# A change to a kernel

A Trainium2 kernel in raw Bass for eight cores. Each change is traced through the code before it is run; then its result is given, and at the end why.

## The kernel

This version passes the check below. Parts that the changes do not touch are left out, as marked.

~~~python
import math
import numpy as np
import ml_dtypes
import concourse.bass as bass
import concourse.mybir as mybir
from concourse.bass_utils import run_bass_kernel_spmd
F32 = mybir.dt.float32
BF16 = mybir.dt.bfloat16
I32 = mybir.dt.int32
AF = mybir.ActivationFunctionType
ALU = mybir.AluOpType
AX = mybir.AxisListType
S = 2048
DM = 2048
H = 16
NOPE = 128
RD = 64
VD = 128
QL = 768
KVL = 512
HID = 5632
NQ = 1024
NT = 16
SCALE = float(1.0 / math.sqrt(192.0))
LN_EPS = 1e-5
RMS_EPS = 1e-6
# ... lines 27 to 40 stand in the diff
C_LO = float(np.float64(2 * np.pi) - np.float64(C_HI) - np.float64(np.float32(C_MID)))
INV2PI = float(1.0 / (2 * np.pi))
LOG1E4_32 = float(np.log(10000.0) / 32.0)
class Count:
# ... lines 45 to 48 left out
    def up(self, *key, by=1):
        self.n += by
        self.table[(self.name,) + key] = self.n
        return self.h, by
    def dma(self, *key):
        return self.up(*key, by=16)
    def also(self, *key):
        self.table[(self.name,) + key] = self.n
    def at(self, *key):
        return self.h, self.table.get((self.name,) + key, 1)
    def now(self):
        return self.h, self.n
class Alloc:
# ... lines 62 to 72 left out
    def sb(self, name, shape, dt, side=None):
        return self.put(name, self.nc.sbuf_tensor("%s__%d" % (name, self.k), shape, dt, side=side))
    def ps(self, name, shape, dt=F32):
        return self.put(name, self.nc.psum_tensor("%s__%d" % (name, self.k), shape, dt))
    def free(self, *names):
        for name in sorted(names, key=lambda n: -self.order[n]):
            self.guards.pop(name).__exit__(None, None, None)
            self.order.pop(name)
class Mem:
    pass
def dram(nc):
    d = Mem()
    def inp(name, shape, dt=F32):
        return nc.dram_tensor(name, shape, dt, kind="ExternalInput").ap()
# ... lines 87 to 98 left out
    d.w_o = inp("w_o", [H * VD, DM])
# ... lines 100 to 104 left out
    d.s_down_b = inp("s_down_b", [128, DM])
    d.y_out = nc.dram_tensor("y", [NQ, DM], F32, kind="ExternalOutput").ap()
    d.x1_scr = nc.dram_tensor("x1_scr", [NQ, DM], F32, kind="Internal").ap()
    return d
def memory(nc):
    al, m = Alloc(nc), Mem()
# ... lines 111 to 118 stand in the diff
    m.epsln = sb("epsln", [128, 1], F32)
    m.epsrms = sb("epsrms", [128, 1], F32)
    m.sgate_c = sb("sgate_c", [128, NH], F32)
    m.sup_c = sb("sup_c", [128, NH], F32)
    m.pos = sb("pos", [128, NT], F32)
    m.second = sb("second", [128, 1], F32)
    m.invf = sb("invf", [128, 32], F32)
    m.invfr = sb("invfr", [128, 32], F32)
    m.st = [sb("st%d" % i, [128, 32], F32) for i in range(3)]
    m.st2 = [sb("st2%d" % i, [128, 32], F32) for i in range(2)]
    m.rs = [sb("rs%d" % i, [128, 8], F32) for i in range(2)]
# ... lines 130 to 145 stand in the diff
    m.cqT = at("cqT", [128, 6, NQ], BF16, 84)
    m.cos = at("cos", [128, NT, 32], F32, 96)
    m.sin = at("sin", [128, NT, 32], F32, 98)
    m.wcq = at("wcq", [128, 16, QL], BF16, 100)
    m.wq = [at("wq%d" % i, [128, 6, 1024], BF16, 100 + 12 * i) for i in range(3)]
    m.wuv = at("wuv", [128, 4, H * VD], BF16, 124)
    m.h = [at("h%d" % i, [128, DM], BF16, 164 + 4 * i) for i in range(2)]
    m.hT = [at("hT%d" % i, [128, 16, 128], BF16, 172 + 4 * i) for i in range(2)]
    m.gkv = at("gkv", [128, KVL], F32, 198)
    m.wkvr = at("wkvr", [128, 16, KVL + RD], BF16, 180)
    m.qa = at("qa", [128, 32, 32], F32, 152)
    m.qb = at("qb", [128, 32, 32], F32, 156)
    m.qr = [at("qr%d" % i, [128, H, 2, 32], BF16, 160 + 2 * i) for i in range(2)]
    m.qrs = [at("qrs%d" % i, [128, H, RD], BF16, 164 + 2 * i) for i in range(2)]
# ... lines 160 to 172 stand in the diff
    m.h2 = [at("h2%d" % i, [128, DM], BF16, (80, 196)[i]) for i in range(2)]
    m.gate = [at("gate%d" % i, [128, NQ], BF16, 80 + 2 * i) for i in range(2)]
    m.h2T = at("h2T", [128, 16, NQ], BF16, 84)
    m.ring = [at("ring%d" % i, [128, 2048], BF16, 116 + 4 * i if i < 5 else 192) for i in range(RING)]
    m.act = [at("act%d" % i, [128, NQ], BF16, 2 * i if i < 32 else 136 + 2 * (i - 32)) for i in range(NH)]
    m.sdbc = at("sdbc", [128, DM], F32, 160)
# ... lines 179 to 181 left out
    m.ps_v = [ps("ps_v%d" % i, [128, 512]) for i in range(2)]
    m.ps_cq = ps("ps_cq", [128, 1024])
    m.ps_t = ps("ps_t", [128, 8, 128], BF16)
    al.free("ps_t", "ps_cq", "ps_v1", "ps_v0", "ps_kv", "ps_h")
    m.ps_nq = ps("ps_nq", [128, 1024])
    m.ps_q = [ps("ps_q%d" % i, [128, 512]) for i in range(2)]
    m.ps_qp = ps("ps_qp", [128, 32, 32])
    m.ps_qt = ps("ps_qt", [64, 16, 128], BF16)
    al.free("ps_qt", "ps_qp")
# ... lines 191 to 201 stand in the diff
    m.ps_gate, m.ps_up = [], []
    for i in range(2):
        m.ps_gate.append(ps("ps_gate%d" % i, [128, 1024]))
        m.ps_up.append(ps("ps_up%d" % i, [128, 1024]))
    al.free("ps_gate0", "ps_gate1", "ps_up0", "ps_up1")
    m.ps_y = [ps("ps_y%d" % i, [128, 512]) for i in range(8)]
# ... lines 208 to 224 left out
        self.wo_in = [c("wo_in%d" % i) for i in range(16)]
# ... lines 226 to 239 left out
def head_of(u):
    return u // UNITS
def slot_of(u):
    return 0 if u % UNITS < 8 else 1
def block_of(u):
    return u % UNITS if u % UNITS < 8 else u % UNITS - 8
def first_of(u):
    return u % UNITS in (0, 8)
def last_of(u):
    return u % UNITS in (7, UNITS - 1)
def pass_of(u):
    return 2 * head_of(u) + slot_of(u)
def is_masked(u):
    return slot_of(u) == 0 or block_of(u) >= 8
# ... lines 254 to 266 stand in the diff
        e.dma_start(out=m.x[x_slot(n)][:, :], in_=src[(n % 8) * 128:(n % 8 + 1) * 128, :]).then_inc(*s.x_in[x_slot(n)].dma(n))
    rows(0)
    e.dma_start(out=m.pos[:, :], in_=d.pos).then_inc(*s.pos_in.dma("positions"))
    rows(1)
    e.dma_start(out=m.gkv[:, :], in_=d.g_kv_b).then_inc(*s.gkv_in.dma("g kv"))
    for n in range(2, NT):
# ... lines 273 to 277 left out
        if n == 5:
            for out_t, in_t in ((m.second[:, :], d.second), (m.gq[:, :], d.g_q_b),
                                (m.sgate_c[:, :], d.s_gate_t), (m.sup_c[:, :], d.s_up_t)):
                e.dma_start(out=out_t, in_=in_t).then_inc(*s.small.dma("constants"))
    for h in range(H):
        e.wait_ge(*s.dve.at("bound", h))
        e.dma_start(out=m.qpe[64:65, h, :], in_=m.bnd[h:h + 1, :]).then_inc(*s.bound_in.dma(h))
    sync_second(e, d, m, s)
def gpsimd_program(e, d, m, s):
# ... lines 287 to 293 left out
    for i in range(4):
        e.dma_start(out=m.wkvr[:, 4 * i:4 * i + 4, :], in_=d.w_kvr[:, 4 * i:4 * i + 4, :]).then_inc(*s.wkvr_in[i].dma("kvr"))
    e.wait_ge(*s.pe.at("kv", 0))
    for i in range(4):
        e.dma_start(out=m.wcq[:, 4 * i:4 * i + 4, :], in_=d.w_cq[:, 4 * i:4 * i + 4, :]).then_inc(*s.wcq_in[i].dma("cq"))
    e.wait_ge(*s.pe.at("kv", 5))
    e.dma_start(out=m.wuv[:, :, :], in_=d.w_uv).then_inc(*s.wuv_in.dma("uv"))
    e.wait_ge(*s.pe.at("projected", NT - 1))
    e.dma_start(out=m.wq[0][:, :, :], in_=d.w_uq_pe).then_inc(*s.wq_in[0].dma("pe"))
# ... lines 303 to 308 stand in the diff
        b = t % 2
        e.wait_ge(*s.dve.at("q products", t))
        if t >= 2:
            e.wait_ge(*s.pe.at("q turned", t - 2))
            e.wait_ge(*s.act.at("q pe squares", t - 2))
        e.tensor_tensor(m.qr[b][:, :, 0, :], qa[:, :, 0, :], qb[:, :, 1, :], ALU.subtract).then_inc(*pool.up("q lower", t))
        e.tensor_tensor(m.qr[b][:, :, 1, :], qa[:, :, 1, :], qb[:, :, 0, :], ALU.add).then_inc(*pool.up("q rotated", t))
# ... lines 316 to 348 stand in the diff
    def turn(n):
        t.wait_ge(*s.act.at("h", n))
        if n == 0:
# ... lines 352 to 355 left out
        for c in range(16):
            i = t.transpose(m.ps_h[:, c, :], m.h[n % 2][:, c * 128:(c + 1) * 128], m.iden[:, :])
            if c in (7, 15):
                i.then_inc(*pe.up("turned", n, c // 8))
# ... lines 360 to 384 left out
    def turn_kv(n):
# ... lines 386 to 389 left out
        elif n:
            t.wait_ge(*s.act.at("kvT", n - 1))
        for c in range(4):
            t.transpose(m.ps_t[:, c, :], m.kvn[n % 2][:, c * 128:(c + 1) * 128], m.iden[:, :])
        t.transpose(m.ps_t[0:64, 4, :], m.kvn[n % 2][:, KVL:KVL + RD], m.iden[:, :]).then_inc(*pe.up("kv turned", n))
# ... lines 395 to 400 left out
    def values(pair, part):
# ... lines 402 to 404 left out
        kc = 2 * pair + part
        for hg in range(4):
# ... lines 407 to 438 left out
    def rotated_part(n):
        if n:
            t.wait_ge(*s.dve.at("q products", n - 1))
        else:
            t.wait_ge(*s.wq_in[0].at("pe"))
            t.wait_ge(*s.dve.at("cqT", NT - 1))
# ... lines 445 to 449 left out
                             m.wq[0][:, c, half * 512:(half + 1) * 512], start=(c == 0), stop=(c == 5))
        i.then_inc(*pe.up("q pe", n))
    def turn_queries(n):
# ... lines 453 to 458 stand in the diff
        i.then_inc(*pe.up("q turned", n))
    def query_head(h):
        if h % 8 == 0:
            t.wait_ge(*s.wq_in[1 + h // 8].at("no", h // 8))
        for n in range(2):
            j = 2 * h + n
            if h < 8:
                if h:
                    t.wait_ge(*(s.act if n else s.dve).at("q", j - 2))
                elif n:
                    t.wait_ge(*s.dve.at("v", 62))
            elif h < 10:
                if h == 8:
                    t.wait_ge(*(s.act if n else s.dve).at("q", j - 2))
                else:
                    t.wait_ge(*s.dve.at("q products", 7))
            else:
                t.wait_ge(*(s.act if n else s.dve).at("q", j - 4))
            for c in range(6):
                i = t.matmul(m.ps_q[n if h < 8 else j % 4][:, :], m.wq[1 + h // 8][:, c, (h % 8) * 128:(h % 8 + 1) * 128],
                             m.cqT[:, c, n * 512:(n + 1) * 512], start=(c == 0), stop=(c == 5))
            i.then_inc(*pe.up("q", j))
# ... lines 481 to 498 stand in the diff
            t.wait_ge(*s.wuk_in[g % 2].at(g))
        for c in range(4):
            i = t.matmul(out, m.wuk[g % 2][:, c, (h % 4) * 128:(h % 4 + 1) * 128], m.kvT[:, c, n * 512:(n + 1) * 512],
# ... lines 502 to 534 stand in the diff
            if i % UNITS == 0:
# ... lines 536 to 543 stand in the diff
                     m.qpe[:, h, sl * 512 + a0:(sl + 1) * 512], start=False, stop=True).then_inc(*pe.up("scores", i))
# ... lines 545 to 577 stand in the diff
    v.memset(m.kpe[64:65, :], 1.0).then_inc(*dve.up("ones row"))
    after()
    v.memset(m.pick[:, 15:16], 1.0).then_inc(*dve.up("pick"))
    v.wait_ge(*s.pool.at("iota mask"))
    v.tensor_scalar(m.iden[:, :], m.idif[:, :], 0.0, None, ALU.is_equal).then_inc(*dve.up("identity"))
    v.wait_ge(*s.act.at("freq"))
    v.wait_ge(*s.pos_in.at("positions"))
    for n in range(NT):
        v.tensor_scalar(m.ta[:, n, :], m.invf[:, :], m.pos[:, n:n + 1], None, ALU.mult).then_inc(*dve.up("angle"))
    after()
    v.tensor_scalar(m.tk[:, :, :], m.ta[:, :, :], INV2PI, None, ALU.mult).then_inc(*dve.up("turns"))
# ... lines 589 to 592 left out
    for part in (C_HI, C_MID, C_LO):
        after()
        v.tensor_scalar(m.t1[:, :, :], m.tk[:, :, :], part, None, ALU.mult).then_inc(*dve.up("part"))
# ... lines 596 to 599 left out
    def stats(n):
# ... lines 601 to 609 left out
        v.reciprocal(st[:, 27:28], st[:, 26:27]).then_inc(*dve.up("rdev", n))
        after()
        v.tensor_scalar(st[:, 28:29], st[:, 24:25], st[:, 27:28], -1.0, ALU.mult, ALU.mult).then_inc(*dve.up("shift", n))
    def turned_left(n):
        v.wait_ge(*s.pe.at("turned", n, 0))
# ... lines 615 to 617 left out
    def kv_rows(n):
        rs = m.rs[n % 2]
        v.wait_ge(*s.act.at("kv dev", n))
        v.reciprocal(rs[:, 4:5], rs[:, 2:3]).then_inc(*dve.up("kv rdev", n))
        after()
        if n >= 2:
            v.wait_ge(*s.pe.at("kv turned", n - 2))
        v.scalar_tensor_tensor(m.kvn[n % 2][:, 0:KVL], kv_bank(m, n)[:, :], rs[:, 4:5], m.gkv[:, :],
                               ALU.mult, ALU.mult).then_inc(*dve.up("kv", n))
    def rotate_key(n):
        v.wait_ge(*(s.act.at("cq dev", n) if n >= 8 else s.pe.at("projected", n)))
        kr = m.ps_cq[:, QL:QL + RD].rearrange("p (two f) -> p two f", two=2)
        v.tensor_tensor(m.ra[:, 0:2, :], kr, m.cos[:, n, :].unsqueeze(1).to_broadcast([128, 2, 32]), ALU.mult).then_inc(*dve.up("k cos", n))
        v.tensor_tensor(m.ra[:, 2:4, :], kr, m.sin[:, n, :].unsqueeze(1).to_broadcast([128, 2, 32]), ALU.mult).then_inc(*dve.up("k sin", n))
        after()
        v.tensor_sub(m.kvn[n % 2][:, KVL:KVL + 32], m.ra[:, 0, :], m.ra[:, 3, :]).then_inc(*dve.up("k lower", n))
        v.tensor_add(m.kvn[n % 2][:, KVL + 32:KVL + 64], m.ra[:, 1, :], m.ra[:, 2, :]).then_inc(*dve.up("k rotated", n))
    def cq_rows(n):
        rs = m.rs[n % 2]
        v.reciprocal(rs[:, 5:6], rs[:, 3:4]).then_inc(*dve.up("cq rdev", n))
        after()
        if n >= 10:
            v.wait_ge(*s.pe.at("cq turned", n - 2))
        v.scalar_tensor_tensor(m.cqn[n % 2][:, :], m.ps_cq[:, 0:QL], rs[:, 5:6], m.gq[:, :],
                               ALU.mult, ALU.mult).then_inc(*dve.up("cq", n))
    def cq_columns(n):
        v.wait_ge(*s.pe.at("cq turned", n))
        v.tensor_copy(m.cqT[:, :, (n - 8) * 128:(n - 7) * 128], m.ps_t[:, 0:6, :]).then_inc(*dve.up("cqT", n))
# ... lines 646 to 652 stand in the diff
    v.wait_ge(*s.gkv_in.at("g kv"))
    v.wait_ge(*s.act.at("trig"))
    v.tensor_mul(m.tk[:, :, :], m.tk[:, :, :], m.t2[:, :, :]).then_inc(*dve.up("half sine"))
    after()
    v.tensor_scalar(m.tk[:, :, :], m.tk[:, :, :], 2.0, None, ALU.mult).then_inc(*dve.up("sine 2"))
    v.tensor_scalar(m.t2[:, :, :], m.t1[:, :, :], -2.0, 1.0, ALU.mult, ALU.add).then_inc(*dve.up("cosine 2"))
# ... lines 659 to 663 left out
    v.tensor_scalar(m.sin[:, :, :], m.t1[:, :, :], 2.0, None, ALU.mult).then_inc(*dve.up("sin"))
    v.tensor_scalar(m.cos[:, :, :], m.t2[:, :, :], -2.0, 1.0, ALU.mult, ALU.add).then_inc(*dve.up("cos"))
    for n in range(8):
# ... lines 667 to 672 left out
        if n == 7:
            v.wait_ge(*s.small.at("constants"))
            v.tensor_scalar(m.mask[64:128, :], m.mdif[64:128, :], 0.0, m.second[64:128, 0:1], ALU.mult, ALU.add).then_inc(*dve.up("mask"))
# ... lines 676 to 702 left out
    def query_sums(n):
        v.wait_ge(*s.act.at("q pe squares", n))
        v.reduce_sum(m.qsf[:, n % 2, :], m.qrs[n % 2][:, :, :], AX.X).then_inc(*dve.up("q pe sums of", n))
        after()
        v.tensor_copy(m.qs[:, n, :], m.qsf[:, n % 2, :]).then_inc(*dve.up("q pe sums", n))
# ... lines 708 to 713 stand in the diff
            v.wait_ge(*s.pool.at("q rotated", n - 1))
        v.tensor_tensor(m.qa[:, :, :], m.ps_qp[:, :, :], m.cos[:, 8 + n, :].unsqueeze(1).to_broadcast([128, 32, 32]),
                        ALU.mult).then_inc(*dve.up("q cos", n))
        v.tensor_tensor(m.qb[:, :, :], m.ps_qp[:, :, :], m.sin[:, 8 + n, :].unsqueeze(1).to_broadcast([128, 32, 32]),
                        ALU.mult).then_inc(*dve.up("q products", n))
# ... lines 719 to 730 stand in the diff
    def bound(h):
        k2, z, r, w = m.kmx[:, 16:17], m.kmx[:, 17:18], m.kmx[:, 18:19], m.kmx[:, 19:20]
# ... lines 733 to 738 stand in the diff
        after()
        v.scalar_tensor_tensor(w, k2, r, z, ALU.mult, ALU.add).then_inc(*dve.up("root", h))
# ... lines 741 to 776 stand in the diff
    copy(m.kvT[:, :, c0:c0 + 256].rearrange("p c (b k) -> p c b k", b=2)[:, :, :, off:off + 64],
         m.ps_t[:, 0:4, :].rearrange("p c (b k) -> p c b k", b=2)).then_inc(*count.up("kvT rows", n))
    copy(m.kpe[0:64, c0:c0 + 256].rearrange("p (b k) -> p b k", b=2)[:, :, off:off + 64],
         m.ps_t[0:64, 4, :].rearrange("p (b k) -> p b k", b=2)).then_inc(*count.up("kvT", n))
def scalar_program(a, d, m, s):
    act = s.act
    def after():
        a.wait_ge(*act.now())
# ... lines 785 to 788 left out
    def deviation(n):
        st = m.st[n % 3]
        a.wait_ge(*s.dve.at("var", n))
        a.activation(st[:, 26:27], st[:, 25:26], AF.Sqrt, bias=m.epsln[:, 0:1]).then_inc(*act.up("dev", n))
    def normalise(n):
        st = m.st[n % 3]
        a.wait_ge(*s.dve.at("shift", n))
        if n >= 2:
            a.wait_ge(*s.pe.at("turned", n - 2, 1))
        a.activation(m.h[n % 2][:, :], m.x[x_slot(n)][:, :], AF.Identity, bias=st[:, 28:29], scale=st[:, 27:28]).then_inc(*act.up("h", n))
    def turned_right(n):
        a.wait_ge(*s.pe.at("turned", n, 1))
        if n >= 2:
            a.wait_ge(*s.pe.at("projected", n - 2))
        a.activation(m.hT[n % 2][:, 8:16, :], m.ps_h[:, 8:16, :], AF.Copy).then_inc(*act.up("hT", n))
    def copy(out, in_):
        return a.activation(out, in_, AF.Copy)
    def kv_root(n):
        rs = m.rs[n % 2]
        a.wait_ge(*s.pe.at("kv", n))
        if n >= 2:
            a.wait_ge(*s.pe.at("kv turned", n - 2))
        a.activation(m.kvn[n % 2][:, 0:KVL], kv_bank(m, n)[:, :], AF.Square, accum_out=rs[:, 0:1]).then_inc(*act.up("kv squares", n))
        after()
        a.activation(rs[:, 2:3], rs[:, 0:1], AF.Sqrt, scale=1.0 / KVL, bias=m.epsrms[:, 0:1]).then_inc(*act.up("kv dev", n))
    def cq_root(n):
        rs = m.rs[n % 2]
        a.wait_ge(*s.pe.at("projected", n))
        if n >= 10:
            a.wait_ge(*s.pe.at("cq turned", n - 2))
        a.activation(m.cqn[n % 2][:, :], m.ps_cq[:, 0:QL], AF.Square, accum_out=rs[:, 1:2]).then_inc(*act.up("cq squares", n))
        after()
        a.activation(rs[:, 3:4], rs[:, 1:2], AF.Sqrt, scale=1.0 / QL, bias=m.epsrms[:, 0:1]).then_inc(*act.up("cq dev", n))
# ... lines 822 to 828 stand in the diff
    deviation(1)
    normalise(1)
    a.wait_ge(*s.dve.at("sine squared"))
    a.activation(m.t2[:, :, :], m.t1[:, :, :], AF.Sqrt, bias=1.0, scale=-1.0).then_inc(*act.up("trig"))
# ... lines 833 to 840 left out
    for n in range(8, NT):
# ... lines 842 to 851 left out
        if n + 2 < NT:
            normalise(n + 2)
        cq_root(n)
        if n >= 10:
            value_rows(j + 5)
# ... lines 857 to 862 stand in the diff
            a.wait_ge(*s.dve.at("q pe sums", n - 2))
        a.activation(m.qrs[n % 2][:, :, :], m.qr[n % 2][:, :, :, :].rearrange("p h two f -> p h (two f)"),
# ... lines 865 to 870 stand in the diff
        a.activation(m.q[:, h, 512:1024], m.ps_q[1 if h < 8 else (2 * h + 1) % 4][:, :], AF.Copy).then_inc(*act.up("q", 2 * h + 1))
        for n in (1, 0):
            if n:
                after()
            else:
                a.wait_ge(*s.dve.at("q", 2 * h))
            if h:
                a.wait_ge(*s.pe.at("q norms", h - 1, n))
            a.activation(m.qsq[n][:, :], m.q[:, h, n * 512:(n + 1) * 512], AF.Square).then_inc(*act.up("q squares", h, n))
    for n in range(8):
        if n:
            rotated_squares(n - 1)
        query_rows(n)
        if n:
            rotated_columns(n - 1)
# ... lines 886 to 903 stand in the diff
            a.wait_ge(*s.pe.at("scores", i))
            if i >= 4:
# ... lines 906 to 919 stand in the diff
            src = (d.wg if i % 2 == 0 else d.wu)[i // 2, :, :]
        else:
            src = d.wd[(i - 2 * NH) // 11, (i - 2 * NH) % 11, :, :]
        e.dma_start(out=m.stg[i % STG][:, :], in_=src).then_inc(*s.stg_in[i % STG].dma(i))
    for tt in range(8):
# ... lines 925 to 928 left out
        else:
            e.wait_ge(*s.pe.at("k", H - 1, 3))
        e.dma_start(out=m.x1t[b][:, :], in_=d.x_own[tt * 128:(tt + 1) * 128, :]).then_inc(*s.xr_in[b].dma("ln2", tt))
# ... lines 932 to 935 left out
def gpsimd_second(e, d, m, s):
    for tt in range(8):
        e.wait_ge(*s.dve.at("x1", tt, 3))
        e.dma_start(out=d.x1_scr[tt * 128:(tt + 1) * 128, :], in_=m.x1t[tt % 2][:, :]).then_inc(*s.x1_out[tt % 2].dma(tt))
    e.wait_ge(*s.pe.at("o", 7, 3))
    e.dma_start(out=m.sdbc[:, :], in_=d.s_down_b).then_inc(*s.s_down_in.dma("s_down"))
# ... lines 942 to 944 left out
    for ds in range(4):
        for tt in range(8):
            i = ds * 8 + tt
            b = i % 4
            if i >= 4:
                e.wait_ge(*s.dve.at("y", i - 4))
                e.dma_start(out=d.y_out[((i - 4) % 8) * 128:((i - 4) % 8 + 1) * 128, (i - 4) // 8 * 512:((i - 4) // 8 + 1) * 512],
                            in_=m.y1[b][:, :]).then_inc(*s.y_out[b].dma(i - 4))
            e.dma_start(out=m.x1r[b][:, :],
                        in_=d.x1_scr[tt * 128:(tt + 1) * 128, ds * 512:(ds + 1) * 512]).then_inc(*s.x1_in[b].dma(i))
    for i in range(28, 32):
        b = i % 4
        e.wait_ge(*s.dve.at("y", i))
        e.dma_start(out=d.y_out[(i % 8) * 128:(i % 8 + 1) * 128, 1536:2048], in_=m.y1[b][:, :]).then_inc(*s.y_out[b].dma(i))
# ... lines 959 to 965 stand in the diff
        t.wait_ge(*s.act.at("ln2 h", tt))
        if tt:
            t.wait_ge(*s.dve.at("h2T", tt - 1))
            t.wait_ge(*s.act.at("h2T", tt - 1))
        for c in range(16):
# ... lines 971 to 988 stand in the diff
        g = 2 * hc + which
        pp = (m.ps_up if which else m.ps_gate)[hc % 2]
# ... lines 991 to 997 left out
    for which in range(2):
# ... lines 999 to 1004 left out
        for which in range(2):
# ... lines 1006 to 1014 left out
    for ds in range(4):
# ... lines 1016 to 1025 left out
        for tt in range(8):
            if ds:
                t.wait_ge(*s.dve.at("y", (ds - 1) * 8 + tt))
# ... lines 1029 to 1045 left out
        for tt in range(8):
            part(9, 11, tt).then_inc(*pe.up("y", ds * 8 + tt))
        pe.also("used", g0 + 9)
        pe.also("used", g0 + 10)
def vector_second(v, d, m, s):
# ... lines 1051 to 1056 left out
    for tt in range(8):
        b = tt % 2
        st = m.st2[b]
        for ds in range(4):
            v.wait_ge(*s.pe.at("o", tt, ds))
            if ds == 0:
                v.wait_ge(*s.xr_in[b].at("ln2", tt))
            xp = m.x1t[b][:, ds * 512:(ds + 1) * 512]
# ... lines 1065 to 1070 stand in the diff
            h2t_left(v, m, s, tt - 1)
        if tt < AHEAD:
            cast(tt)
        v.wait_ge(*s.act.at("ln2 dev", tt))
        v.reciprocal(st[:, 27:28], st[:, 26:27]).then_inc(*dve.up("ln2 rdev", tt))
        v.wait_ge(*dve.now())
        v.tensor_scalar(st[:, 28:29], st[:, 24:25], st[:, 27:28], -1.0, ALU.mult, ALU.mult).then_inc(*dve.up("ln2 shift", tt))
    h2t_left(v, m, s, 7)
    for hc in range(NH):
# ... lines 1080 to 1083 left out
        v.scalar_tensor_tensor(m.act[hc][:, :], m.ps_up[hc % 2][:, :], m.sup_c[:, hc:hc + 1], m.gate[hc % 2][:, :],
                               ALU.mult, ALU.mult).then_inc(*dve.up("act", hc))
    v.wait_ge(*s.s_down_in.at("s_down"))
    for ds in range(4):
# ... lines 1088 to 1091 left out
        for tt in range(8):
# ... lines 1093 to 1097 left out
            v.tensor_mul(m.y1[b][:, :], m.ps_y[tt][:, :], m.sdbc[:, ds * 512:(ds + 1) * 512]).then_inc(*dve.up("scaled", i))
# ... lines 1099 to 1101 left out
def h2t_left(v, m, s, tt):
    v.wait_ge(*s.pe.at("h2 turned", tt, 0))
    v.tensor_copy(m.h2T[:, 0:8, tt * 128:(tt + 1) * 128], m.ps_t2[:, 0:8, :]).then_inc(*s.dve.up("h2T", tt))
def scalar_second(a, d, m, s):
    act = s.act
    def h2t_right(tt):
        a.wait_ge(*s.pe.at("h2 turned", tt, 1))
        a.activation(m.h2T[:, 8:16, tt * 128:(tt + 1) * 128], m.ps_t2[:, 8:16, :], AF.Copy).then_inc(*act.up("h2T", tt))
    for tt in range(8):
# ... lines 1111 to 1113 left out
        a.activation(st[:, 26:27], st[:, 25:26], AF.Sqrt, bias=m.epsln[:, 0:1]).then_inc(*act.up("ln2 dev", tt))
# ... lines 1115 to 1150 left out
def kernel(**inputs):
# ... lines 1152 to 1180 left out
    for core in range(8):
# ... lines 1182 to 1192 left out
    for core in range(8):
        b, rows = sels[core]
        y[b][rows] = np.asarray(res.results[core]["y"], dtype=np.float32)
    return y
~~~

## The check

Each version is built for the chip and then run in the instruction-level simulator with its race detector on. The run must end, and the outputs must be finite and agree with the reference within bounds. A version can fail by a data race, a semaphore race, a deadlock, NaN or inf, wrong values, a read of memory that it has not written, or a refusal by the build. The simulator fills memory that was never written with NaN and refuses most reads of bytes that still belong to an earlier tile.

## Change 1, to the kernel above

~~~diff
--- before.py
+++ after.py
@@ -27,14 +27,15 @@
 MAGIC = 8388608.0
 NH = HID // 128
 TOP = 229344
-BASE = TOP - 200 * 1024
+BASE = TOP - 201 * 1024
 STG = 3
 RING = 6
 AHEAD = 4
 UNITS = 24
 NU = H * UNITS
-KRING = 4
-LOOK = 3
+KRING = 3
+LOOK = 2
+VP = VD + 2
 ROOT_BITS = float(0x1FBD1DF5)
 C_HI = 6.28125
 C_MID = float(np.float32(2 * np.pi - C_HI))
@@ -111,8 +112,8 @@
     m.al = al
     sb, ps = al.sb, al.ps
     def at(name, shape, dt, kb):
-        return nc.alloc_sbuf_tensor_at(name, shape, dt, offset=BASE + int(kb * 1024))
-    m.ones_mat = sb("ones_mat", [128, 128], BF16)
+        return nc.alloc_sbuf_tensor_at(name, shape, dt, offset=BASE + int((kb if kb < 64 else kb + 1) * 1024))
+    m.ones_16 = sb("ones_16", [64, 16], BF16)
     m.iden = sb("iden", [128, 128], BF16)
     m.pick = sb("pick", [128, 143], BF16)
     m.mask = sb("mask", [128, 64], BF16)
@@ -130,16 +131,17 @@
     m.qs = sb("qs", [128, 8, 16], BF16)
     m.qsf = sb("qsf", [128, 2, 16], F32)
     m.kmx = sb("kmx", [16, 32], F32)
-    m.ra = sb("ra", [128, 4, 32], F32)
+    m.rec = [sb("rec%d" % i, [128, 2], F32) for i in range(2)]
     m.bnd = sb("bnd", [16, NQ], BF16)
-    m.kvn = [sb("kvn%d" % i, [128, KVL + RD], BF16) for i in range(2)]
+    m.kvn = [sb("kvn0", [128, KVL + RD], BF16), at("kvn1", [128, KVL + RD], BF16, 162.5)]
+    m.ra = at("ra", [128, 4, 32], F32, 162)
     m.x = [at("x%d" % i, [128, DM], F32, 8 * i if i < 4 else 140 + 8 * (i - 4)) for i in range(6)]
     m.ta, m.tk, m.t1, m.t2 = [at("trig%d" % i, [128, NT, 32], F32, 32 + 2 * i) for i in range(4)]
     m.cqn = [at("cqn%d" % i, [128, QL], BF16, 156 + 1.5 * i) for i in range(2)]
     m.gq = at("gq", [128, QL], F32, 159)
     m.idif = at("idif", [128, 128], F32, 46)
     m.mdif = at("mdif", [128, 64], F32, 46.5)
-    m.v = at("v", [128, H, 16, VD], BF16, 0)
+    m.v = at("v", [128, H, 16, VP], BF16, 0)
     m.wo_sb = at("wo_sb", [128, 16, DM], BF16, 0)
     m.kvT = at("kvT", [128, 4, S], BF16, 64)
     m.kpe = at("kpe", [65, S], BF16, 80)
@@ -160,13 +162,14 @@
     m.qsq = [at("qsq%d" % i, [128, 512], BF16, 96 + 2 * i) for i in range(2)]
     m.q = at("q", [128, H, NQ], BF16, 136)
     m.qpe = at("qpe", [65, H, NQ], BF16, 168)
-    m.kno = [at("kno%d" % i, [128, S], BF16, 84 + 4 * i) for i in range(KRING)]
-    m.p = [at("p%d" % i, [128, 512], BF16, 108 + i) for i in range(4)]
-    m.rec = [at("rec%d" % i, [128, 512], F32, 112 + 2 * i) for i in range(2)]
-    m.ksq = at("ksq", [128, S], BF16, 116)
-    m.kpe_sq = at("kpe_sq", [64, S], BF16, 120)
+    m.kno = [at("kno%d" % i, [128, S], BF16, 108 + 4 * i) for i in range(KRING)]
+    m.p = [at("p%d" % i, [128, 512], BF16, 84 + i) for i in range(4)]
+    m.cn = [at("cn%d" % i, [128, 2, 128], BF16, 92 + 0.5 * i) for i in range(2)]
+    m.ksq = at("ksq", [128, S], BF16, 120)
+    m.kpe_sq = at("kpe_sq", [64, S], BF16, 196)
     m.wuk = [at("wuk%d" % i, [128, 4, 512], BF16, 100 + 4 * i) for i in range(2)]
-    m.qn = at("qn", [16, NQ], F32, 132)
+    m.qn = [at("qn%d" % i, [16, NQ], F32, (132, 88)[i]) for i in range(2)]
+    m.wo_last = at("wo_last", [128, DM], BF16, 192)
     m.x1t = [at("x1t%d" % i, [128, DM], F32, 64 + 8 * i) for i in range(2)]
     m.x1r = [at("x1r%d" % i, [128, 512], F32, 64 + 2 * i) for i in range(4)]
     m.y1 = [at("y1%d" % i, [128, 512], F32, 72 + 2 * i) for i in range(4)]
@@ -191,11 +194,11 @@
     m.ps_q += [ps("ps_q%d" % i, [128, 512]) for i in (2, 3)]
     m.ps_k = [ps("ps_k%d" % i, [128, 512]) for i in range(2)]
     al.free("ps_k1", "ps_k0", "ps_q3", "ps_q2", "ps_q1", "ps_q0", "ps_nq")
+    m.ps_x = [None, [ps("ps_x1%d" % i, [128, 512]) for i in range(2)]]
     m.ps_s = [ps("ps_s%d" % i, [128, 512]) for i in range(3)]
-    m.ps_cx = [ps("ps_cx%d" % i, [128, 512]) for i in range(2)]
-    m.ps_sm = [ps("ps_sm%d" % i, [128, 512]) for i in range(2)]
+    m.ps_x[0] = [ps("ps_x0%d" % i, [128, 512]) for i in range(2)]
     m.ps_f = ps("ps_f", [128, 512])
-    al.free("ps_f", "ps_sm1", "ps_sm0", "ps_cx1", "ps_cx0", "ps_s2", "ps_s1", "ps_s0")
+    al.free("ps_f", "ps_x01", "ps_x00", "ps_s2", "ps_s1", "ps_s0", "ps_x11", "ps_x10")
     m.ps_o = [ps("ps_o%d" % i, [128, 512]) for i in range(6)]
     m.ps_t2 = ps("ps_t2", [128, 16, 128], BF16)
     al.free("ps_t2", *["ps_o%d" % i for i in range(6)])
@@ -254,13 +257,24 @@
 def start_of(u):
     return 64 * (block_of(u) % 8) if is_masked(u) else 0
 def key_step(u):
+    h, r = head_of(u), u % UNITS
+    return (h + LOOK, {5: 0, 7: 1, 21: 2, 23: 3}[r]) if h < H - LOOK and r in (5, 7, 21, 23) else None
+def norm_step(u):
+    h, r = head_of(u), u % UNITS
+    if r in (9, 11) and h < H - LOOK:
+        return h + LOOK, (r - 9) // 2
+    return (h - 1 + LOOK, 2 + r // 2) if r in (1, 3) and 1 <= h <= H - LOOK else None
+def ctx_done(u):
     r = u % UNITS
-    return r // 2 if head_of(u) < H - LOOK and r in (1, 3, 5, 7) else None
-def norm_step(u):
-    r = u % UNITS
-    return (r - 10) // 2 if head_of(u) < H - LOOK and r in (10, 12, 14, 16) else None
-def key_count(s, h, n):
-    return s.act if n % 2 or h >= LOOK else s.dve
+    return 4 * head_of(u) + (3, 7, 19, 23).index(r) if r in (3, 7, 19, 23) else None
+def ctx_turn(u):
+    return ctx_done(u - 2) if u >= 2 else None
+def ctx_bank(m, k):
+    return m.ps_x[k // 2 % 2][k % 2]
+def ctx_rows(m, k):
+    return ctx_bank(m, k)[:, 0:2 * (VD + 1)].rearrange("p (c f) -> p c f", c=2)
+def ctx_columns(m, k):
+    return ctx_bank(m, k)[:, 260:388].bitcast(BF16)
 def sync_program(e, d, m, s):
     def rows(n):
         src = d.x_oth if n < 8 else d.x_own
@@ -303,6 +317,7 @@
     e.dma_start(out=m.wq[1][:, :, :], in_=d.w_uq_no[0, :, :, :]).then_inc(*s.wq_in[1].dma("no", 0))
     e.wait_ge(*s.pe.at("v", 63))
     e.dma_start(out=m.wq[2][:, :, :], in_=d.w_uq_no[1, :, :, :]).then_inc(*s.wq_in[2].dma("no", 1))
+    e.memset(m.v[:, :, :, VD:VP], 1.0).then_inc(*pool.up("ones column"))
     qa = m.qa[:, :, :].rearrange("p (h two) f -> p h two f", two=2)
     qb = m.qb[:, :, :].rearrange("p (h two) f -> p h two f", two=2)
     for t in range(8):
@@ -316,33 +331,27 @@
     e.wait_ge(*s.pe.at("q pe", 7))
     for g in range(2):
         e.dma_start(out=m.wuk[g][:, :, :], in_=d.w_uk[g, :, :, :]).then_inc(*s.wuk_in[g].dma(g))
-    def key_squares(h, n):
-        e.wait_ge(*key_count(s, h, n).at("k", h, n))
-        if h:
-            e.wait_ge(*s.pe.at("k norms", h - 1, n))
-        sl = slice(n * 512, (n + 1) * 512)
-        e.tensor_tensor(m.ksq[:, sl], m.kno[h % KRING][:, sl], m.kno[h % KRING][:, sl], ALU.mult).then_inc(*pool.up("k squares", h, n))
-    for h in range(LOOK):
-        for n in range(4):
-            key_squares(h, n)
-    for i in range(NU + 2):
-        if i < NU and is_masked(i):
+    for i in range(NU):
+        if is_masked(i):
             a0 = start_of(i)
+            if a0 % 128:
+                if i >= 4:
+                    e.wait_ge(*s.pe.at("values", i - 4))
+                e.memset(m.p[i % 4][:, a0 - 64:a0], 0.0).then_inc(*pool.up("left of the diagonal", i))
             e.wait_ge(*s.act.at("exp", i))
             e.tensor_tensor(m.p[i % 4][:, a0:a0 + 64], m.p[i % 4][:, a0:a0 + 64], m.mask[:, :], ALU.mult).then_inc(*pool.up("masked", i))
-        if i >= 4 and key_step(i - 4) is not None:
-            key_squares(head_of(i - 4) + LOOK, key_step(i - 4))
-        if i >= 2 and (i - 2) % UNITS == 20:
-            h = head_of(i - 2)
+        h = head_of(i)
+        if i % UNITS == 10:
             if h:
                 e.wait_ge(*s.pe.at("values", h * UNITS - 1))
                 e.dma_start(out=m.wo_sb[:, h - 1, :], in_=d.w_o[(h - 1) * 128:h * 128, :]).then_inc(*s.wo_in[h - 1].dma("o"))
-            if h in (3 - LOOK, 7 - LOOK):
-                g = 2 if h == 3 - LOOK else 3
+            if h == H - 1:
+                e.wait_ge(*s.pe.at("scores", 14 * UNITS - 1))
+                e.dma_start(out=m.wo_last[:, :], in_=d.w_o[h * 128:(h + 1) * 128, :]).then_inc(*s.wo_in[h].dma("o"))
+            if h in (4 - LOOK, 8 - LOOK):
+                g = 2 if h == 4 - LOOK else 3
                 e.wait_ge(*s.pe.at("k", 4 * g - 5, 3))
                 e.dma_start(out=m.wuk[g % 2][:, :, :], in_=d.w_uk[g, :, :, :]).then_inc(*s.wuk_in[g % 2].dma(g))
-    e.wait_ge(*s.pe.at("values", NU - 1))
-    e.dma_start(out=m.wo_sb[:, H - 1, :], in_=d.w_o[(H - 1) * 128:H * 128, :]).then_inc(*s.wo_in[H - 1].dma("o"))
     gpsimd_second(e, d, m, s)
 def tensor_program(t, d, m, s):
     pe = s.pe
@@ -453,6 +462,8 @@
         t.wait_ge(*s.pool.at("q rotated", n))
         if n:
             t.wait_ge(*s.act.at("q pe", n - 1))
+        else:
+            t.wait_ge(*s.dve.at("k pe max", 1))
         rows = m.qr[n % 2][:, :, :, :].rearrange("p h two f -> p h (two f)")
         for h in range(H):
             i = t.transpose(m.ps_qt[:, h, :], rows[:, h, :], m.iden[:, :])
@@ -481,18 +492,31 @@
     def query_norms(h):
         for n in range(2):
             t.wait_ge(*s.act.at("q squares", h, n))
+            if h == 0:
+                t.wait_ge(*s.dve.at("k pe max", 0))
+            elif h == 8:
+                t.wait_ge(*s.act.at("q length", 0))
             t.matmul(m.ps_nq[:, n * 512:(n + 1) * 512], m.pick[:, 15 - h:143 - h], m.qsq[n][:, :],
-                     start=(h == 0), stop=(h == H - 1)).then_inc(*pe.up("q norms", h, n))
+                     start=(h % 8 == 0), stop=(h % 8 == 7)).then_inc(*pe.up("q norms", h, n))
+    def rotated_norms():
+        t.wait_ge(*s.dve.at("q pe sums", 7))
+        for n in range(8):
+            t.matmul(m.ps_nq[0:16, n * 128:(n + 1) * 128], m.qs[:, n, :], m.iden[:, :], start=False, stop=False)
+    def rotated_key_norms():
+        t.wait_ge(*s.act.at("k pe squares"))
+        after = m.ps_qt[0:16, :, :].rearrange("p h f -> p (h f)").bitcast(F32)
+        for n in range(4):
+            out = (m.ps_nq[0:16, :] if n < 2 else after)[:, n % 2 * 512:(n % 2 + 1) * 512]
+            t.matmul(out, m.ones_16[:, :], m.kpe_sq[:, n * 512:(n + 1) * 512], start=True, stop=True).then_inc(*pe.up("k pe norms", n))
     for n in range(8):
         rotated_part(n)
+        if n == 0:
+            rotated_key_norms()
         query_head(n)
         if n:
             query_norms(n - 1)
             turn_queries(n - 1)
     turn_queries(7)
-    for h in range(8, H):
-        query_head(h)
-        query_norms(h - 1)
     def project_keys(h, n, out):
         g = h // 4
         if h % 4 == 0 and n == 0:
@@ -502,33 +526,33 @@
                          start=(c == 0), stop=(c == 3))
         i.then_inc(*pe.up("k", h, n))
     def key_norms(h, n, out):
-        t.wait_ge(*s.pool.at("k squares", h, n))
-        t.wait_ge(*s.act.at("k pe squares"))
-        sl = slice(n * 512, (n + 1) * 512)
-        t.matmul(out, m.pick[:, 15 - h:143 - h], m.ksq[:, sl], start=True, stop=False)
-        t.matmul(out, m.pick[0:64, 15 - h:143 - h], m.kpe_sq[:, sl], start=False, stop=True).then_inc(*pe.up("k norms", h, n))
-    def first_keys(h):
-        for n in range(4):
-            j = 4 * h + n
-            if j == 0:
-                t.wait_ge(*s.act.at("q pe", 7))
-            if j >= 2:
-                t.wait_ge(*key_count(s, (j - 2) // 4, j % 2).at("k", (j - 2) // 4, (j - 2) % 4))
-            project_keys(h, n, m.ps_k[j % 2][:, :])
-    def first_norms(h):
-        for n in range(4):
-            if h:
-                t.wait_ge(*s.dve.at("k max", h - 1, n))
-            key_norms(h, n, m.ps_q[n][:, :])
-    first_keys(0)
-    t.wait_ge(*s.dve.at("q pe sums", 7))
-    for n in range(8):
-        t.matmul(m.ps_nq[0:16, n * 128:(n + 1) * 128], m.qs[:, n, :], m.iden[:, :], start=False, stop=False)
+        t.wait_ge(*s.dve.at("k squares", h, n))
+        t.matmul(out, m.pick[:, 15 - h:143 - h], m.ksq[:, n * 512:(n + 1) * 512], start=True, stop=True).then_inc(*pe.up("k norms", h, n))
+    def first_norms(j):
+        if j:
+            t.wait_ge(*s.dve.at("k max", (j - 1) // 4, (j - 1) % 4))
+        key_norms(j // 4, j % 4, m.ps_k[1][:, :])
+    for h in range(8, H):
+        j = h - 8
+        query_head(h)
+        if h == 8:
+            rotated_norms()
+        query_norms(h - 1)
+        if j:
+            t.wait_ge(*s.act.at("k", (j - 1) // 4, (j - 1) % 4))
+        else:
+            t.wait_ge(*s.act.at("q pe", 7))
+        project_keys(j // 4, j % 4, m.ps_k[0][:, :])
+        if j:
+            first_norms(j - 1)
+    rotated_norms()
     query_norms(H - 1)
-    for h in range(1, LOOK):
-        first_keys(h)
-        first_norms(h - 1)
-    first_norms(LOOK - 1)
+    first_norms(7)
+    def turn_context(k):
+        t.wait_ge(*s.dve.at("ctx rows", k))
+        for c in range(2):
+            i = t.transpose(ctx_columns(m, k)[:, c * 128:(c + 1) * 128], m.cn[k % 2][:, c, :], m.iden[:, :])
+        i.then_inc(*pe.up("ctx turned", k))
     for i in range(NU + 2):
         if i < NU:
             h, sl, kc, a0 = head_of(i), slot_of(i), block_of(i), start_of(i)
@@ -536,8 +560,10 @@
                 t.wait_ge(*s.bound_in.at(h))
             if i >= 3:
                 t.wait_ge(*s.act.at("exp", i - 3))
-            elif i == 2:
-                t.wait_ge(*s.dve.at("k max", LOOK - 1, 3))
+            elif i < 2:
+                t.wait_ge(*(s.act if i else s.dve).at("q", 28 + i))
+            else:
+                t.wait_ge(*s.dve.at("q", 30))
             t.matmul(m.ps_s[i % 3][:, a0:512], m.kno[h % KRING][:, kc * 128:(kc + 1) * 128],
                      m.q[:, h, sl * 512 + a0:(sl + 1) * 512], start=True, stop=False)
             t.matmul(m.ps_s[i % 3][:, a0:512], m.kpe[:, kc * 128:(kc + 1) * 128],
@@ -545,33 +571,39 @@
         if i < 2:
             continue
         u = i - 2
-        h, kc, a0, b = head_of(u), block_of(u), start_of(u), pass_of(u) % 2
-        hk, n = h + LOOK, key_step(u)
-        if n is not None:
-            if n:
+        h, kc, p = head_of(u), block_of(u), pass_of(u)
+        if key_step(u) is not None:
+            hk, n = key_step(u)
+            if n % 2:
                 t.wait_ge(*s.act.at("k", hk, n - 1))
-            elif h:
+            elif n:
+                t.wait_ge(*s.dve.at("k max", hk, 1))
+            else:
                 t.wait_ge(*s.dve.at("k max", hk - 1, 3))
             project_keys(hk, n, m.ps_f[:, :])
-        n = norm_step(u)
-        if n is not None:
-            if n:
-                t.wait_ge(*s.dve.at("k max", hk, n - 1))
-            else:
-                t.wait_ge(*s.act.at("k", hk, 3))
+        if norm_step(u) is not None:
+            hk, n = norm_step(u)
+            t.wait_ge(*(s.dve.at("k max", hk, n - 1) if n % 2 else s.act.at("k", hk, n + 1)))
             key_norms(hk, n, m.ps_f[:, :])
-        t.wait_ge(*(s.pool.at("masked", u) if is_masked(u) else s.act.at("exp", u)))
-        if first_of(u) and pass_of(u) >= 2:
-            t.wait_ge(*s.dve.at("ctx", pass_of(u) - 2))
-        t.matmul(m.ps_cx[b][:, a0:512], m.v[:, h, kc, :], m.p[u % 4][:, a0:512], start=first_of(u), stop=last_of(u))
-        t.matmul(m.ps_sm[b][:, a0:512], m.ones_mat[:, :], m.p[u % 4][:, a0:512], start=first_of(u),
-                 stop=last_of(u)).then_inc(*pe.up("values", u))
+        if ctx_turn(u) is not None:
+            turn_context(ctx_turn(u))
+        first = start_of(u) // 128
+        for c in range(3, first - 1, -1):
+            if c == 3:
+                t.wait_ge(*s.act.at("exp", u))
+            if c == first and is_masked(u):
+                t.wait_ge(*s.pool.at("masked", u))
+            if kc == 0 and c % 2 and p >= 2:
+                t.wait_ge(*s.dve.at("ctx", 2 * (p - 2) + c // 2))
+            i2 = t.matmul(ctx_rows(m, 2 * p + c // 2)[:, c % 2, :], m.p[u % 4][:, c * 128:(c + 1) * 128], m.v[:, h, kc, 0:VD + 1],
+                          start=(kc == 0 and c % 2 == 1), stop=(kc == 8 * slot_of(u) + 2 * c + 1))
+        i2.then_inc(*pe.up("values", u))
     tensor_second(t, d, m, s)
 def vector_program(v, d, m, s):
     dve = s.dve
     def after():
         v.wait_ge(*dve.now())
-    v.memset(m.ones_mat[:, :], 1.0).then_inc(*dve.up("ones"))
+    v.memset(m.ones_16[:, :], 1.0).then_inc(*dve.up("ones"))
     v.memset(m.pick[:, :], 0.0).then_inc(*dve.up("zeros"))
     v.memset(m.epsln[:, :], LN_EPS).then_inc(*dve.up("eps"))
     v.memset(m.epsrms[:, :], RMS_EPS).then_inc(*dve.up("eps"))
@@ -646,7 +678,7 @@
     def value_rows(n):
         kc, hg = n // 4, n % 4
         v.wait_ge(*s.pe.at("v", n))
-        v.tensor_copy(m.v[:, hg * 4:(hg + 1) * 4, kc, :], m.ps_v[0][:, :].rearrange("p (h f) -> p h f", h=4)).then_inc(*dve.up("v", n))
+        v.tensor_copy(m.v[:, hg * 4:(hg + 1) * 4, kc, 0:VD], m.ps_v[0][:, :].rearrange("p (h f) -> p h f", h=4)).then_inc(*dve.up("v", n))
     stats(0)
     turned_left(0)
     stats(1)
@@ -708,6 +740,13 @@
     def query_rows(h):
         v.wait_ge(*s.pe.at("q", 2 * h))
         v.tensor_copy(m.q[:, h, 0:512], m.ps_q[0 if h < 8 else (2 * h) % 4][:, :]).then_inc(*dve.up("q", 2 * h))
+    def rotated_key_max():
+        for i in range(2):
+            ps = m.ps_qt[0:16, :, :].rearrange("p h f -> p (h f)").bitcast(F32) if i else m.ps_nq[0:16, :]
+            v.wait_ge(*s.pe.at("k pe norms", 2 * i + 1))
+            v.reduce_max(m.kmx[:, 20 + i:21 + i], ps, AX.X).then_inc(*dve.up("k pe max", i))
+        after()
+        v.reduce_max(m.kmx[:, 22:23], m.kmx[:, 20:22], AX.X).then_inc(*dve.up("k pe max of all"))
     for n in range(8):
         v.wait_ge(*s.pe.at("q pe", n))
         if n:
@@ -719,12 +758,15 @@
         query_rows(n)
         if n:
             query_sums(n - 1)
+        else:
+            rotated_key_max()
     query_sums(7)
-    for h in range(8, H):
-        query_rows(h)
-    def key_rows(h, n, ps):
-        v.wait_ge(*s.pe.at("k", h, n))
-        v.tensor_copy(m.kno[h % KRING][:, n * 512:(n + 1) * 512], ps).then_inc(*dve.up("k", h, n))
+    def key_squares(h, n):
+        sl = slice(n * 512, (n + 1) * 512)
+        v.wait_ge(*s.act.at("k", h, n))
+        if h:
+            v.wait_ge(*s.pe.at("k norms", h - 1, n))
+        v.tensor_tensor(m.ksq[:, sl], m.kno[h % KRING][:, sl], m.kno[h % KRING][:, sl], ALU.mult).then_inc(*dve.up("k squares", h, n))
     def key_max(h, n, ps):
         v.wait_ge(*s.pe.at("k norms", h, n))
         v.reduce_max(m.kmx[:, n:n + 1], ps, AX.X).then_inc(*dve.up("k max", h, n))
@@ -733,6 +775,8 @@
         after()
         v.reduce_max(k2, m.kmx[:, 0:4], AX.X).then_inc(*dve.up("k max of", h))
         after()
+        v.tensor_add(k2, k2, m.kmx[:, 22:23]).then_inc(*dve.up("k max of both", h))
+        after()
         v.tensor_scalar(z.bitcast(I32), k2.bitcast(I32), 0.5, ROOT_BITS, ALU.mult, ALU.add).then_inc(*dve.up("root guess", h))
         after()
         v.reciprocal(r, z).then_inc(*dve.up("over guess", h))
@@ -741,36 +785,44 @@
         after()
         if h:
             v.wait_ge(*s.bound_in.at(h - 1))
-        else:
-            v.wait_ge(*s.act.at("q length"))
-        v.tensor_scalar(m.bnd[:, :], m.qn[:, :], w, -0.51, ALU.mult, ALU.mult).then_inc(*dve.up("bound", h))
-    def first_bound(h):
-        for n in range(4):
-            key_max(h, n, m.ps_q[n][0:16, :])
-        bound(h)
-    for h in range(LOOK):
-        for n in (0, 2):
-            key_rows(h, n, m.ps_k[0][:, :])
-        if h:
-            first_bound(h - 1)
-    first_bound(LOOK - 1)
-    def normalise(p):
-        h, sl, b = p // 2, p % 2, p % 2
-        v.wait_ge(*s.pe.at("values", h * UNITS + (UNITS - 1 if sl else 7)))
-        v.reciprocal(m.rec[b][:, :], m.ps_sm[b][:, :]).then_inc(*dve.up("one over sum", p))
-        after()
-        v.scalar_tensor_tensor(m.q[:, h, sl * 512:(sl + 1) * 512], m.ps_cx[b][:, :], 1.0, m.rec[b][:, :],
-                               ALU.mult, ALU.mult).then_inc(*dve.up("ctx", p))
+        if h in (0, 8):
+            v.wait_ge(*s.act.at("q length", h // 8))
+        v.tensor_scalar(m.bnd[:, :], m.qn[h // 8][:, :], w, -0.51, ALU.mult, ALU.mult).then_inc(*dve.up("bound", h))
+    for h in range(8, H):
+        j = h - 8
+        query_rows(h)
+        if j:
+            key_max((j - 1) // 4, (j - 1) % 4, m.ps_k[1][0:16, :])
+        if j == 4:
+            bound(0)
+        key_squares(j // 4, j % 4)
+    key_max(1, 3, m.ps_k[1][0:16, :])
+    bound(1)
+    def normalise(k):
+        v.reciprocal(m.rec[k % 2][:, :], ctx_rows(m, k)[:, :, VD]).then_inc(*dve.up("one over sum", k))
+        after()
+        if k >= 2:
+            v.wait_ge(*s.pe.at("ctx turned", k - 2))
+        v.tensor_tensor(m.cn[k % 2][:, :, :], ctx_rows(m, k)[:, :, 0:VD],
+                        m.rec[k % 2][:, :].unsqueeze(2).to_broadcast([128, 2, VD]), ALU.mult).then_inc(*dve.up("ctx rows", k))
     for u in range(NU):
-        h = head_of(u)
-        if last_of(u):
-            normalise(pass_of(u))
-        n = norm_step(u)
-        if n is not None:
-            key_max(h + LOOK, n, m.ps_f[0:16, :])
+        if u and key_step(u - 1) is not None:
+            key_squares(*key_step(u - 1))
+        if ctx_turn(u) is not None:
+            context_columns(v, m, s, ctx_turn(u))
+        if ctx_done(u) is not None:
+            v.wait_ge(*s.pe.at("values", u))
+            normalise(ctx_done(u))
+        if norm_step(u) is not None:
+            h, n = norm_step(u)
+            key_max(h, n, m.ps_f[0:16, :])
             if n == 3:
-                bound(h + LOOK)
+                bound(h)
     vector_second(v, d, m, s)
+def context_columns(v, m, s, k):
+    v.wait_ge(*s.pe.at("ctx turned", k))
+    q0 = k % 4 * 256
+    v.tensor_copy(m.q[:, k // 4, q0:q0 + 256], ctx_columns(m, k)).then_inc(*s.dve.up("ctx", k))
 def kv_columns(copy, e, m, s, count, n):
     off, c0 = (64, n * 256) if n < 8 else (0, (n - 8) * 256)
     e.wait_ge(*s.pe.at("kv turned", n))
@@ -822,7 +874,7 @@
     def value_rows(n):
         kc, hg = n // 4, n % 4
         a.wait_ge(*s.pe.at("v", n))
-        a.activation(m.v[:, hg * 4:(hg + 1) * 4, kc, :], m.ps_v[1][:, :].rearrange("p (h f) -> p h f", h=4), AF.Copy).then_inc(*act.up("v", n))
+        a.activation(m.v[:, hg * 4:(hg + 1) * 4, kc, 0:VD], m.ps_v[1][:, :].rearrange("p (h f) -> p h f", h=4), AF.Copy).then_inc(*act.up("v", n))
     deviation(0)
     normalise(0)
     turned_right(0)
@@ -857,6 +909,8 @@
             value_rows(j + 7)
     for j in range(49, 64, 2):
         value_rows(j)
+    a.wait_ge(*s.dve.at("kvT", NT - 1))
+    a.activation(m.kpe_sq[:, :], m.kpe[0:64, :], AF.Square).then_inc(*act.up("k pe squares"))
     def rotated_squares(n):
         a.wait_ge(*s.pool.at("q rotated", n))
         if n >= 2:
@@ -865,6 +919,8 @@
                      AF.Square).then_inc(*act.up("q pe squares", n))
     def rotated_columns(n):
         a.wait_ge(*s.pe.at("q turned", n))
+        if n == 0:
+            a.wait_ge(*s.pe.at("k pe norms", 3))
         a.activation(m.qpe[0:64, :, n * 128:(n + 1) * 128], m.ps_qt[:, :, :], AF.Copy).then_inc(*act.up("q pe", n))
     def query_rows(h):
         a.wait_ge(*s.pe.at("q", 2 * h + 1))
@@ -886,18 +942,18 @@
     rotated_squares(7)
     rotated_columns(7)
     a.wait_ge(*s.dve.at("q pe sums", 7))
-    for h in range(8, H):
-        query_rows(h)
+    def query_lengths(g):
+        a.wait_ge(*s.pe.at("q norms", 8 * g + 7, 1))
+        a.activation(m.qn[g][:, :], m.ps_nq[0:16, :], AF.Sqrt).then_inc(*act.up("q length", g))
     def key_rows(h, n, ps):
         a.wait_ge(*s.pe.at("k", h, n))
         a.activation(m.kno[h % KRING][:, n * 512:(n + 1) * 512], ps, AF.Copy).then_inc(*act.up("k", h, n))
-    for h in range(LOOK):
-        for n in (1, 3):
-            key_rows(h, n, m.ps_k[1][:, :])
-        if h == 0:
-            a.activation(m.kpe_sq[:, :], m.kpe[0:64, :], AF.Square).then_inc(*act.up("k pe squares"))
-            a.wait_ge(*s.pe.at("q norms", H - 1, 1))
-            a.activation(m.qn[:, :], m.ps_nq[0:16, :], AF.Sqrt).then_inc(*act.up("q length"))
+    for h in range(8, H):
+        query_rows(h)
+        if h == 8:
+            query_lengths(0)
+        key_rows((h - 8) // 4, (h - 8) % 4, m.ps_k[0][:, :])
+    query_lengths(1)
     for i in range(NU + 2):
         if i < NU:
             a0 = start_of(i)
@@ -906,14 +962,14 @@
                 a.wait_ge(*s.pe.at("values", i - 4))
             a.activation(m.p[i % 4][:, a0:512], m.ps_s[i % 3][:, a0:512], AF.Exp, scale=SCALE).then_inc(*act.up("exp", i))
         if i >= 2 and key_step(i - 2) is not None:
-            key_rows(head_of(i - 2) + LOOK, key_step(i - 2), m.ps_f[:, :])
+            key_rows(*key_step(i - 2), m.ps_f[:, :])
     scalar_second(a, d, m, s)
 def ring_free(s, i):
     return s.pe.at("used", i - RING)
 def sync_second(e, d, m, s):
     def weights(i):
         if i == 0:
-            e.wait_ge(*s.pe.at("values", NU - 1))
+            e.wait_ge(*s.pe.at("scores", 12 * UNITS - 1))
         if i >= STG:
             e.wait_ge(*s.dve.at("cast", i - STG))
         if i < 2 * NH:
@@ -959,7 +1015,7 @@
     for i in range(28, 32):
         e.wait_ge(*s.y_out[i % 4].at(i))
 def o_bank(tt, ds):
-    return (tt * 4 + ds + 4) % 6
+    return (tt * 4 + ds + 2) % 6
 def tensor_second(t, d, m, s):
     pe = s.pe
     def turn(tt):
@@ -971,18 +1027,28 @@
             i = t.transpose(m.ps_t2[:, c, :], m.h2[tt % 2][:, c * 128:(c + 1) * 128], m.iden[:, :])
             if c in (7, 15):
                 i.then_inc(*pe.up("h2 turned", tt, c // 8))
-    t.wait_ge(*s.dve.at("ctx", 2 * H - 1))
+    def turn_context(k):
+        t.wait_ge(*s.dve.at("ctx rows", k))
+        for c in range(2):
+            i = t.transpose(ctx_columns(m, k)[:, c * 128:(c + 1) * 128], m.cn[k % 2][:, c, :], m.iden[:, :])
+        i.then_inc(*pe.up("ctx turned", k))
+    t.wait_ge(*s.dve.at("ctx", 4 * H - 3))
     for tt in range(8):
         for ds in range(4):
             n = tt * 4 + ds
             if n >= 6:
                 t.wait_ge(*s.dve.at("x1", (n - 6) // 4, (n - 6) % 4))
+            elif n >= 4:
+                t.wait_ge(*s.dve.at("ctx", 4 * H - 6 + n))
             for c in range(16):
                 if n == 0:
                     t.wait_ge(*s.wo_in[c].at("o"))
                 i = t.matmul(m.ps_o[o_bank(tt, ds)][:, :], m.q[:, c:c + 1, tt * 128:(tt + 1) * 128],
-                             m.wo_sb[:, c:c + 1, ds * 512:(ds + 1) * 512], start=(c == 0), stop=(c == 15))
+                             m.wo_sb[:, c:c + 1, ds * 512:(ds + 1) * 512] if c < H - 1 else m.wo_last[:, ds * 512:(ds + 1) * 512],
+                             start=(c == 0), stop=(c == 15))
             i.then_inc(*pe.up("o", tt, ds))
+            if n == 0:
+                turn_context(4 * H - 1)
         if tt:
             turn(tt - 1)
     def gate_up(hc, which, nt):
@@ -1065,6 +1131,8 @@
             v.tensor_add(xp, m.ps_o[o_bank(tt, ds)][:, :], xp).then_inc(*dve.up("x1", tt, ds))
             v.wait_ge(*dve.now())
             v.bn_stats(st[:, ds * 6:(ds + 1) * 6], xp).then_inc(*dve.up("x1 stats", tt, ds))
+            if tt == 0 and ds == 0:
+                context_columns(v, m, s, 4 * H - 1)
         v.wait_ge(*dve.now())
         v.bn_aggr(st[:, 24:26], st[:, 0:24]).then_inc(*dve.up("ln2 var", tt))
         if tt:
~~~

### Trace

1. Hunks in order.
- Constants: BASE drops 1 KiB, KRING 3, LOOK 2, VP = 130.
- Memory: `at` adds 1 KiB from kb 64 up. `ones_16` replaces `ones_mat`, `rec` shrinks, and `kvn1` and `ra` move to fixed offsets. `v` widens; `kno`, `p`, `cn`, `ksq`, `kpe_sq`, `qn[1]` and `wo_last` get new places.
- PSUM: `ps_x` replaces `ps_cx` and `ps_sm`.
- Step functions: key, norm and context schedules are rewritten.
- Pool: ones column, memset left of the diagonal, no key squares, `wo_last` load.
- PE: rotated key norms, query norms in two groups of eight heads, keys interleaved with heads 8..15, context in rows with a turn.
- DVE: key squares, k pe max, `bound`, `normalise`, `context_columns`.
- ACT: early `kpe_sq`, `query_lengths(g)`, all key copies.
- Second half: `o_bank` shift, last context turn after the first o group, earlier staging wait.

2. Stack side of SBUF. BASE falls by 1024 B. `ones_mat` 256 B becomes 32 B, `ra` 512 B becomes two `rec` of 8 B, and 1152 B of `kvn1` leave. About 1870 B are saved, more than 1024 B even with small padding. `v` is 16·16·130·2 = 66560 B = 65 KiB from 0, and `kvT` now starts at 65. The sum closes.

3. `kvn1` at 162.5 is 1152 B, to 163.625; `ra` is 162..162.5; `gq` is 159..162; `h0` starts at 164. These are disjoint. `qr1` (162..164) comes later: Pool waits `dve "q products"` 1, behind PE `q pe`, which waits `cqT` 15, after kv turned 15 on PE. Ordered.

4. PSUM. `ps_nq` takes banks 0-1, `ps_q0..3` 2-5, `ps_k` 6-7. Later `ps_x[1]` is 0-1, `ps_s` 2-4, `ps_x[0]` 5-6, `ps_f` 7. Scores 0 to bank 2 wait dve q 28, scores 1 to bank 3 act q 29, scores 2 to bank 4 dve q 30. Pass 0 c=3 writes bank 6 (`ps_k0`) after `exp` 0, behind ACT's last key copy. Its c=1 writes bank 5 (`ps_q3`), whose reader act q 31 is also ahead of `exp` 0. Bank 7 has `k max` 1,3 as its first wait. Good.

5. Accumulation in a context bank: is an open group cleared? Each bank holds c and c-1 columns. For kc=0 the loop goes 3,2,1,0, and `start` is true at c=3 and c=1 only, so each bank is cleared once and the even half finds clear bits and overwrites. The later transpose clears bits as the Trainium skill's PSUM page states. It waits `ctx rows` k, when both groups are complete (u%24=3 for c 0,1 in slot 0, as kc = 2c+1). Nothing is still open.

6. Pool memset: i=1, a0=64, clears p[1] columns 0:64 with no wait. p1 is at 85, inside `cqT` (84..96). Pool has already waited `exp` 0, hence scores 0, hence all q projections on PE. For i>=4 `values i-4` is awaited. Closed.

7. Key buffers during heads 8..15. j=0..3 write `kno0` (108..112, old wq0), j=4..7 `kno1` (112..116, old wq1), and `ksq` is 120..124, old wq1. wq1 is last read by q 15, ahead of k 0,0 on PE. `wuk` 100..108 loads after q pe 7. Ordered.

8. Now `qn`: `m.qn = [at(... (132, 88)[i])]`, [16, 1024] F32, 4096 B per partition. `qn[0]` covers 132..136 on partitions 0-15. `m.wq[2]` is `at(..., 100 + 12 * 2)`, that is 124..136, of 6·1024·2 = 12288 B. The shift of 1 KiB applies to both. So `qn[0]` lies exactly over c=4 and c=5 of wq[2]. Is wq[2] finished when `qn[0]` is written?

9. The writer: ACT at h == 8 runs `query_lengths(0)`, waiting `pe "q norms"` 7,1 only, then writes `qn[0]`. Before the change the single `qn` was written after q norms 15, when all heads were projected. The reader is `query_head(h)`, which uses `m.wq[1 + h // 8][:, c, ...]`, so heads 8..15 read wq[2] for c 0..5.

10. PE order by hand at h=8: query_head(8), rotated_norms, query_norms(7) (increments q norms 7,0 and 7,1), project_keys(0,0). At h=9: query_head(9), whose only wait is `dve "q products"` 7, long met. Its c=4 and c=5 matmuls read 132..136. ACT's Sqrt waits for an increment ahead of head 9, and head 9 waits for nothing after the Sqrt. The read and write are unordered in either direction. Could project_keys(0,0) supply an edge? It waits `act "q pe"` 7, which precedes `query_lengths(0)`. It does not.

11. What follows: project_keys at h=9 (j=1) waits `act "k"` 0,0, issued after the Sqrt. Heads 10..15 therefore surely read wq[2] with fp32 square roots in partitions 0-15 of the last two chunks, taken as bf16. The low halves are arbitrary bit patterns, so q values would be badly off or even non-finite. Conversely no later write restores the weights.

12. `qn[1]` at 88..92 lies in `cqT`. `query_lengths(1)` waits q norms 15,1, behind every read of `cqT`, and `p` ends at 88. This one is sound. The reader `bound(0)` takes `q length` 0 before reading `qn[0]`, which protects `qn` itself and not the weights.

13. Remaining places, briefly. `ps_nq` at the group change: query_norms(8) with start waits `q length` 0. `kpe_sq` 196..200 over `gkv` waits kvT 15. `wo_last` 192..196 ends where `kpe_sq` starts. The second `turn_context` waits `ctx rows` 63. Its bank is `ps_x[1][1]`, bank 1; `o_bank(0,0)` is 2, and bank 1 comes at n=5, which waits ctx 63. No cyclic wait shows: q squares 8 need q norms 7, which need squares 7.

14. Forecast. The fault at `qn[0]` over wq[2] is present on every schedule: PE's head 9 reads against ACT's Sqrt with no edge either way. It comes before any output exists, so the race detector should meet it ahead of the wrong or non-finite values that heads 10..15 would give. A build refusal is less likely, since fixed offsets overlap deliberately throughout.

Verdict before the run: it fails with a data race (chance of passing: 4 in 100).

### Result

The version failed with a data race.

~~~text
RaceCondition: Single-core race (core 0)
WRITE(qn0_101) without proper synchronization with prior op READ(wq2_70) which is PE instruction #1783, but this WRITE is only synchronized with PE instructions through #1768.
Prior Instruction I-2643 :  PE Matmult out=[dt.float32@ps_q3__38_set:[[512, 128], [1, 512]]] in=[dt.bfloat16@cqT_64_set+4608:[[6144, 128], [1, 512]], dt.bfloat16@wq2_70_set+4224:[[6144, 128], [1, 128]]] start_tensor_calc=False stop_tensor_calc=False tile_size=(128, 128) tile_position=(0, 0) 
Current Instruction I-14711 : ACT Activation out=[dt.float32@qn0_101_set:[[1024, 16], [1, 1024]]] in=[dt.float32@ps_nq__32_set:[[1024, 16], [1, 1024]], 0, 1, 0] func=ActivationFunctionType.Sqrt  update:S[act_done]++1
~~~

## Why change 1 failed

Another version passed the same check. Against the failing version (the hunks that bear on the fault; one other is left out):

~~~diff
--- before.py
+++ after.py
@@ -162,13 +162,13 @@
     m.qsq = [at("qsq%d" % i, [128, 512], BF16, 96 + 2 * i) for i in range(2)]
     m.q = at("q", [128, H, NQ], BF16, 136)
     m.qpe = at("qpe", [65, H, NQ], BF16, 168)
-    m.kno = [at("kno%d" % i, [128, S], BF16, 108 + 4 * i) for i in range(KRING)]
+    m.kno = [at("kno%d" % i, [128, S], BF16, (108, 112, 132)[i]) for i in range(KRING)]
     m.p = [at("p%d" % i, [128, 512], BF16, 84 + i) for i in range(4)]
     m.cn = [at("cn%d" % i, [128, 2, 128], BF16, 92 + 0.5 * i) for i in range(2)]
     m.ksq = at("ksq", [128, S], BF16, 120)
     m.kpe_sq = at("kpe_sq", [64, S], BF16, 196)
     m.wuk = [at("wuk%d" % i, [128, 4, 512], BF16, 100 + 4 * i) for i in range(2)]
-    m.qn = [at("qn%d" % i, [16, NQ], F32, (132, 88)[i]) for i in range(2)]
+    m.qn = [at("qn%d" % i, [16, NQ], F32, (116, 88)[i]) for i in range(2)]
     m.wo_last = at("wo_last", [128, DM], BF16, 192)
     m.x1t = [at("x1t%d" % i, [128, DM], F32, 64 + 8 * i) for i in range(2)]
     m.x1r = [at("x1r%d" % i, [128, 512], F32, 64 + 2 * i) for i in range(4)]
~~~

`query_lengths(0)` on ACT waits only `pe.at("q norms", 8 * g + 7, 1)`, that is q norms 7,1, then writes `m.qn[0]` at 132..136. `wq[2]` spans 124..136, 2 KiB per chunk, so those bytes are chunks 4 and 5, which `query_head` reads for heads 8 to 15.

PE issues `query_norms(7)`, four matmuls of `project_keys(0, 0)`, then head 9. The message agrees. The write is ordered through PE #1768; then come 1769-1772 for the keys, 1773-1778 for head 9 n=0 and 1779-1784 for n=1. #1783 is therefore chunk 4 (`wq2` offset 4224 = 4·1024 + 128, into `ps_q3`). Head 9 waits only for `q products` 7, so nothing orders the pair.

The passing kernel wrote its single `qn` at 132 after q norms 15, behind every query projection.

The repair puts `qn[0]` at 116..120, inside `wq[1]`, whose last reader is head 7, ahead of that increment. It moves `kno[2]` to 132..136, first written in the unit loop, after all query projections. This is a cure. The deciding rule, an awaited increment covering only what PE issued up to it, rests on the code and the message. A chip would be harmed: heads 10 to 15 are projected after a wait on `act "k"` 0,0, queued behind the Sqrt, so they read overwritten weights. That consequence is not run.

The trace in hindsight. Steps 8 to 10 decided it: the overlap of `qn[0]` with chunks 4 and 5 of `wq[2]`, and head 9 having no wait on the Sqrt. The message names that pair, and its chunk-4 read matches. Step 11's account of heads 10 to 15 follows from the code but was not run.

Step 13 left out that `qpe` (32 KiB from 168) covers both `kpe_sq` and `wo_last`. The waits on `k pe norms` 3 and on scores 14·24−1 close those overlaps. The trace named no second fault. The later version's pass settles in the simulator the doubts closed in steps 3, 4, 6, 7, 12 and 13, as far as the one hunk left out does not touch them.

To carry over. When a buffer at a fixed offset starts being written earlier, because one pass is split into groups, check that the wait before the first write covers the last read of every older buffer on those bytes, not only the source it consumes.
